# A change to a kernel

A Trainium2 kernel in raw Bass. Each change is traced through the code before it is run; then its result is given, and at the end why.

## The inputs

From the reference program:

~~~python
kernel_name = 'mk_flamingo_gated_d1_seqx_r4_4e4fe0'
~~~

The reference program's inputs, by name, type and shape:

~~~text
x: float32 [2, 1024, 256]
ctx_768: float32 [2, 64, 192]
g_xattn: float32 [1]
g_ffn: float32 [1]
L0_xattn_g_x: float32 [256]
L0_xattn_b_x: float32 [256]
L0_xattn_g_c: float32 [192]
L0_xattn_b_c: float32 [192]
L0_xattn_Wq: float32 [256, 1024]
L0_xattn_Wk: float32 [192, 1024]
L0_xattn_Wv: float32 [192, 1024]
L0_xattn_Wo: float32 [1024, 256]
L0_ffn_router_w: float32 [256, 8]
L0_ffn_router_b: float32 [8]
L0_ffn_w1: float32 [8, 256, 512]
L0_ffn_b1: float32 [8, 512]
L0_ffn_w2: float32 [8, 512, 256]
L0_ffn_b2: float32 [8, 256]
L0_ffn_sw1: float32 [2, 256, 512]
L0_ffn_sb1: float32 [2, 512]
L0_ffn_sw2: float32 [2, 512, 256]
L0_ffn_sb2: float32 [2, 256]
~~~

## The kernel

This version passes the check below. Parts that the changes do not touch are left out, as marked.

~~~python
import numpy as np
import concourse.bass as bass
from concourse import mybir
from contextlib import ExitStack
F32 = mybir.dt.float32
F32R = mybir.dt.float32r
I32 = mybir.dt.int32
U32 = mybir.dt.uint32
ALU = mybir.AluOpType
ACT = mybir.ActivationFunctionType
AX = mybir.AxisListType
P = 128
BATCH, SEQ, D = 2, 1024, 256
TOK = BATCH * SEQ
NT = TOK // P
TPB = SEQ // P
KD = D // P
# ... lines 18 to 21 left out
E, S, HID = 8, 2, 512
HC = HID // P
SHC = S * HC
TOPK = 2
SLOT_TILES = TOK * TOPK // P + E - 1
SLOTS = SLOT_TILES * P
SUB = 256
TPS = SUB // P
NSUB = TOK // SUB
EARLY = 6
PAIRS = SHC // 2
# ... lines 33 to 37 left out
GROUPS = ((0, 4), (4, 8), (8, NT))
LEAD = 4
ROW = D + 1
# ... lines 41 to 43 left out
def build(nc, x, ctx, g_xattn, g_ffn, g_x, b_x, g_c, b_c, Wq, Wk, Wv, Wo,
          router_w, router_b, w1, b1, w2, b2, sw1, sb1, sw2, sb2, out):
    st = ExitStack()
    with st:
# ... lines 48 to 54 left out
        y_tok = nc.dram_tensor("y_tok", [TOPK * TOK + SLOTS, D], F32, kind="Internal").ap()
        HT_WORDS, W_WORDS, SW_WORDS = SHC * SUB, E * HC * D, S * KD * HID
        AT_X = 0
        AT_COLS = AT_X + NT * D
        AT_Y = AT_COLS + 2 * KD * SUB
        AT_YT = AT_Y + NT * ROW
        AT_W = AT_YT + KD * TOK
        AT_SW = AT_W + 2 * W_WORDS
        AT_STEP = AT_SW + 4 * SW_WORDS
        AT_W2 = AT_STEP + 2 * SUB * 2 + 2 * HT_WORDS
        END = AT_W2 + W_WORDS
        assert AT_COLS + W_WORDS <= AT_YT + EARLY * KD * SUB
        ALIGN = 32
        origin = -(-nc.sbuf_base // ALIGN) * ALIGN
        sb("mapped", [P, END])
        def at_words(name, shape, word, dt=F32):
            return nc.alloc_sbuf_tensor_at(name, shape, dt, offset=origin + 4 * word)
        def split(name, shape, hi_word, lo_word):
            return (at_words(name + "_hi", shape, hi_word, F32R), at_words(name + "_lo", shape, lo_word, F32R))
        xs_all = at_words("xs_all", [P, NT, D], AT_X)
        y_all = at_words("y_all", [P, NT, ROW], AT_Y)
        yT = at_words("yT", [P, NT, KD, P], AT_YT)
        A_WORDS = BATCH * KD * HJ
        A = split("A", [P, BATCH, KD, HJ], AT_W, AT_W + A_WORDS)
        VW = split("VW", [P, BATCH, NPAIR, D], AT_W + 2 * A_WORDS, AT_W + 3 * A_WORDS)
        w1_raw = at_words("w1_raw", [P, E, KD, HID], AT_W)
        w1_s = split("w1", [P, E, KD, HID], AT_W + W_WORDS, AT_W)
        w2_raw = at_words("w2_raw", [P, E, HC, D], AT_W2)
        w2_s = split("w2", [P, E, HC, D], AT_COLS, AT_W2)
        sw_raw = at_words("sw_raw", [P, 2 * SW_WORDS], AT_SW + 2 * SW_WORDS)
        sw_s = split("sw", [P, 2 * SW_WORDS], AT_SW, AT_SW + 2 * SW_WORDS)
        sw1_s = [v[:, 0:SW_WORDS].rearrange("p (s k n) -> p s k n", s=S, k=KD) for v in sw_s]
        sw2_s = [v[:, SW_WORDS:].rearrange("p (m n) -> p m n", m=SHC) for v in sw_s]
        wk_sb = at_words("wk_sb", [P, KC, INNER], AT_Y)
        wv_sb = at_words("wv_sb", [P, KC, INNER], AT_Y + KC * INNER)
        wq_sb = at_words("wq_sb", [P, KD, INNER], AT_YT)
        wo_sb = at_words("wo_sb", [P, NPAIR, D], AT_YT + KD * INNER)
# ... lines 92 to 101 left out
        assert end <= AT_W + 4 * A_WORDS
        (Eb0, Eb1, half_sum, zbuf, xn_raw, xn_hi, xn_lo, pt_hi, pt_lo, ybuf, yTb, vbd), scratch = row_of(AT_STEP, [
            ("Eb0", [P, H, CTX], F32), ("Eb1", [P, H, CTX], F32), ("half_sum", [P, H, CTX // 2], F32),
            ("zbuf", [P, 2, D], F32), ("xn_raw", [P, 2, KD, P], F32), ("xn_hi", [P, 2, KD, P], F32R),
            ("xn_lo", [P, 2, KD, P], F32R), ("pt_hi", [P, NPAIR, P], F32R), ("pt_lo", [P, NPAIR, P], F32R),
            ("ybuf", [P, 2, D], F32), ("yTb", [P, 2, KD, P], F32), ("vbd", [P, NPAIR, BATCH, P], F32)])
        Eb = (Eb0, Eb1)
        NVEC, NCVEC = SHC + 2 * KD + E * HC, 2 * KC
        PADT, PADE = NT // 2, E // 2
        (zero_row, vec_rows, cvec_rows, b2_rows, st1, ones, before, iota_e_i, iota_tile_i, iota_slot_i, iota_e, iota_tile, iota_slot,
         oh, chosen, run_t0, run_t1, run_e0, run_e1, full_tile, tiles_e, start_e, tot, place, picked, pos_f, passed,
         emap_f, dif, ex, den), end = row_of(scratch, [
             ("zero_row", [P, ROW], F32), ("vec_rows", [NVEC, P], F32), ("cvec_rows", [NCVEC, CK], F32), ("b2_rows", [COPIES * GAP, D], F32),
             ("st1", [P, NT, 6], F32), ("ones", [P, P], F32),
             ("before", [P, P], F32),
             ("iota_e_i", [P, E], I32), ("iota_tile_i", [P, NT], I32), ("iota_slot_i", [P, SLOT_TILES], I32),
             ("iota_e", [P, E], F32), ("iota_tile", [P, NT], F32), ("iota_slot", [P, SLOT_TILES], F32),
             ("oh", [P, TOPK, NT, E], F32), ("chosen", [P, NT, E], F32),
# ... lines 120 to 132 left out
        early = shared_buffers("early", AT_COLS, AT_STEP)
        late = shared_buffers("late", AT_W + W_WORDS, AT_W + W_WORDS + 2 * KD * SUB)
# ... lines 135 to 167 left out
        emap = sb("emap", [P, SLOT_TILES], I32)
# ... lines 169 to 179 left out
        ld_sw, ld_w1, ld_w2 = (sem(n) for n in ("ld_sw", "ld_w1", "ld_w2"))
# ... lines 181 to 201 left out
        sw_hi_ready, sw_ready, w1_hi_ready, w1_ready, w2_hi_ready, w2_dve, w2_pool = (
            sem(n) for n in ("sw_hi_ready", "sw_ready", "w1_hi_ready", "w1_ready", "w2_hi_ready", "w2_dve", "w2_pool"))
        route, chosen_ready, count_psum, dif_ready, ex_ready, pos_ready, routed_all = (
            sem(n) for n in ("route", "chosen_ready", "count_psum", "dif_ready", "ex_ready", "pos_ready", "routed_all"))
        cols_hi, cols_ready, comb_ready, ct_psum, bias_hi, cur_ready, sh_psum, sh_raw, sh_hi, sh_lo, acc_psum, acc_free = (
            sem(n) for n in ("cols_hi", "cols_ready", "comb_ready", "ct_psum", "bias_hi", "cur_ready", "sh_psum", "sh_raw",
                             "sh_hi", "sh_lo", "acc_psum", "acc_free"))
        second_choice, scattered = sem("second_choice"), sem("scattered")
# ... lines 210 to 215 left out
        bias_psum, bias_added = sem("bias_psum"), sem("bias_added")
# ... lines 217 to 221 left out
        y_tok_tiles = y_tok[0:TOPK * TOK, :].rearrange("(k t p) d -> p k t d", k=TOPK, p=P)
        block = st.enter_context(nc.Block())
        def at(t):
            return bass.ds(t, 1)
        def peeled(t):
            return isinstance(t, int)
        STEPS = range(-LEAD, NT + 3)
        LOOP0, LOOP1 = LEAD, NT - LEAD
# ... lines 230 to 232 left out
        def attention(eng, step, before={}):
            for i in range(STEPS.start, LOOP0):
                if i in before:
                    before[i]()
                step(i, i % 2, lambda t: 0 <= t < NT, i)
            with eng.Fori(0, (LOOP1 - LOOP0) // 2) as j:
                for par in range(2):
                    step(LOOP0 + par + j * 2, par, lambda t: True, None)
            for i in range(LOOP1, STEPS.stop):
                if i in before:
# ... lines 243 to 273 stand in the diff
        def _(sp):
            sp.dma_start(ctx_sb[:, :], ctx.rearrange("b j c -> (b j) c")).then_inc(ld_ctx, 16)
            sp.dma_start(wk_sb[0:CK], Wk.rearrange("(k p) n -> p k n", p=CK)).then_inc(ld_k, 16)
# ... lines 277 to 296 left out
            sp.dma_start(x_slot_tiles.rearrange("s p d -> p s d"),
                         zero_row[:, :].unsqueeze(1).broadcast_to([P, SLOT_TILES, ROW])).then_inc(zero_filled, 16)
            sp.wait_ge(o_psum, NT)
            sp.dma_start(w1_raw[:, :, :, :], w1.rearrange("e (k p) n -> p e k n", p=P)).then_inc(ld_w1, 16)
# ... lines 301 to 303 left out
            sp.dma_start(w2_raw[:, :, :, :], w2.rearrange("e (m p) n -> p e m n", p=P)).then_inc(ld_w2, 16)
            sp.wait_ge(scattered, 16 * TOPK * NT)
            sp.wait_ge(sh_lo, EARLY * PAIRS)
# ... lines 307 to 316 left out
            sp.wait_ge(ye_psum, SLOT_TILES)
            sp.wait_ge(y_stored[0], 16 * ((SLOT_TILES + 1) // 2))
            sp.wait_ge(y_stored[1], 16 * (SLOT_TILES // 2))
# ... lines 320 to 323 left out
            with sp.Fori(0, NT // TPS) as t:
                sp.wait_ge(out_ready, t * TPS + TPS)
                tiles = bass.ds(t * TPS, TPS)
                sp.dma_start(out_rows[:, tiles, :], xs_all[:, tiles, :]).then_inc(out_stored, 16)
            sp.wait_ge(out_stored, 16 * NT // TPS)
        @block.gpsimd
        def _(pool):
# ... lines 331 to 346 left out
            nc.gpsimd.iota(iota_slot_i[:, :], [[1, SLOT_TILES]], base=0, channel_multiplier=0).then_inc(counters, 1)
            nc.gpsimd.iota(spare[:, :], [[P, SLOT_TILES]], base=TOPK * TOK, channel_multiplier=1).then_inc(counters, 1)
            nc.gpsimd.memset(comb_cur[:, :, :], 0.0).then_inc(counters, 1)
            nc.gpsimd.memset(zero_row[:, 0:D], 0.0).then_inc(zeros_ready, 1)
            nc.gpsimd.iota(zero_row[:, D:].bitcast(I32), [[1, 1]], base=TOPK * TOK + SLOTS, channel_multiplier=0
                           ).then_inc(zeros_ready, 1)
            def twice(group):
                first, end = GROUPS[group]
# ... lines 355 to 379 left out
            def step(i, par, has, fixed):
                q = 1 - par
                if has(i + 1):
                    pool.wait_ge(exp_ready, i + 2)
                    if fixed is None or i >= 0:
                        pool.wait_ge(sum_ready, i + 1)
                    nc.gpsimd.tensor_tensor(half_sum[:, :, :], Eb[q][:, :, 0:CTX // 2], Eb[q][:, :, CTX // 2:], ALU.add
                                            ).then_inc(half_ready, 1)
                if has(i - 1):
                    pool.wait_ge(mv2_ready, i)
                    nc.gpsimd.tensor_tensor(ve2[:, q:q + 1], mv2[:, q, 1:2], eps_col[:, :], ALU.add).then_inc(ve2_ready, 1)
                    pool.wait_ge(ve2_ready, i)
                    nc.gpsimd.tensor_tensor(r2[:, q:q + 1], ve2[:, q:q + 1], minus_half[:, 0:1], ALU.pow
                                            ).then_inc(r2_ready, 1)
                if has(i + 1):
                    pool.wait_ge(rcp_ready, i + 2)
                    for g in range(2):
                        heads = slice(g * H // 2, (g + 1) * H // 2)
                        nc.gpsimd.tensor_tensor(Eb[q][:, heads, :], Eb[q][:, heads, :],
                                                rinv[:, q, heads].unsqueeze(2).broadcast_to([P, H // 2, CTX]), ALU.mult
                                                ).then_inc(p_ready, 1)
                if has(i + 3):
                    pool.wait_ge(xn_hi_ready, i + 4)
                    nc.gpsimd.tensor_tensor(xn_lo[:, q, :, :], xn_raw[:, q, :, :], xn_hi[:, q, :, :].bitcast(F32),
                                            ALU.subtract).then_inc(xn_ready, 1)
                if fixed in SW_STEPS:
                    for n in SW_STEPS[fixed]:
                        piece = slice(n * SW_PIECE, (n + 1) * SW_PIECE)
                        pool.wait_ge(sw_hi_ready, n + 1)
                        nc.gpsimd.tensor_tensor(sw_s[1][:, piece], sw_raw[:, piece], sw_s[0][:, piece].bitcast(F32),
                                                ALU.subtract).then_inc(sw_ready, 1)
            (cols_h, cols_l), stage, (hT_h, hT_l) = early
            def columns_rest(c):
                pool.wait_ge(cols_hi, c + 1)
                nc.gpsimd.tensor_tensor(cols_l[:, :, :, :], yT[:, c * TPS:(c + 1) * TPS, :, :],
                                        cols_h[:, :, :, :].bitcast(F32), ALU.subtract).then_inc(cols_ready, 1)
            attention(pool, step, {-1: others, NT - 2: first_names, NT - 1: lambda: columns_rest(0)})
            for c in LATER:
                for j in range(PAIRS):
                    pool.wait_ge(sh_hi, c * PAIRS + j + 1)
                    pair = slice(2 * j, 2 * j + 2)
                    nc.gpsimd.tensor_tensor(hT_l[:, pair, :], stage[:, j % 2, :, :], hT_h[:, pair, :].bitcast(F32),
                                            ALU.subtract).then_inc(sh_lo, 1)
                columns_rest(c + 1)
# ... lines 424 to 426 left out
            for k in range(TOPK):
                if k:
                    pool.wait_ge(scattered, 16 * NT)
                    name_rows(k)
                pool.wait_ge(second_choice, k + 1)
# ... lines 432 to 439 stand in the diff
                pool.wait_ge(ye_ready, s + 1)
                nc.gpsimd.indirect_dma_start(y_tok, bass.IndirectOffsetOnAxis(ap=dest[:, s:s + 1], axis=0),
                                             ysl[:, s % 2, :], None).then_inc(y_stored[s % 2], 16)
        @block.scalar
        def _(act):
# ... lines 445 to 449 left out
            for v, n in ((sb1.rearrange("s (m p) -> (s m) p", p=P), SHC), (g_x.rearrange("(k p) -> k p", p=P), KD),
                         (b_x.rearrange("(k p) -> k p", p=P), KD), (b1.rearrange("e (m p) -> (e m) p", p=P), E * HC)):
# ... lines 452 to 455 left out
            nc.scalar.activation(cvec_col[:, :], bank[0][0:CK, 2 * P:2 * P + NCVEC], ACT.Copy).then_inc(cvec_ready, 1)
# ... lines 457 to 460 left out
            def blocks(dst, n, src, scale):
# ... lines 462 to 464 left out
                for a in range(2):
                    rows = slice(a * DH, (a + 1) * DH)
                    nc.scalar.activation(dst[rows, g * 4:(g + 1) * 4, :, a * CTX:(a + 1) * CTX], src[rows],
                                         ACT.Copy, scale=float(scale)).then_inc(kv_ready, 1)
# ... lines 469 to 472 left out
            nc.scalar.activation(vec_col[:, :], bank[7][:, 0:NVEC], ACT.Copy).then_inc(vec_ready, 1)
# ... lines 474 to 481 left out
            def values_out():
                for n in range(2):
                    blocks(vbd, 2 + n, bank[V_BANKS[n]], 1.0)
                for n, (b, c) in enumerate(VW_ORDER):
                    act.wait_ge(vw_psum, n + 1)
                    nc.scalar.activation(VW[0][:, b, c:c + 2, :],
                                         bank[VW_BANKS[n % len(VW_BANKS)]].rearrange("p (c n) -> p c n", c=2),
                                         ACT.Copy).then_inc(vw_hi, 1)
                act.wait_ge(ld_gate, 32)
                nc.scalar.activation(tg[:, :], gate[:, :], ACT.Tanh).then_inc(tg_ready, 1)
            def step(i, par, has, fixed):
# ... lines 493 to 504 left out
                if has(i + 3):
# ... lines 506 to 513 left out
                    nc.scalar.activation(xn_hi[:, q, :, :], xn_raw[:, q, :, :], ACT.Copy).then_inc(xn_hi_ready, 1)
# ... lines 515 to 520 left out
                if has(i - 1):
# ... lines 522 to 525 left out
                    nc.scalar.activation(yTb[:, q, :, :], src, ACT.Copy)
                    nc.scalar.activation(yT[:, at(i - 1), :, :].rearrange("p a k n -> p (a k) n"), src, ACT.Copy
                                         ).then_inc(yt_ready, 1)
                    nc.scalar.activation(y_all[:, at(i - 1), 0:D].rearrange("p a d -> p (a d)"), ybuf[:, q, :], ACT.Copy
                                         ).then_inc(y_kept, 1)
                if fixed in SW_STEPS:
                    act.wait_ge(ld_sw, 32)
                    for n in SW_STEPS[fixed]:
                        piece = slice(n * SW_PIECE, (n + 1) * SW_PIECE)
                        nc.scalar.activation(sw_s[0][:, piece], sw_raw[:, piece], ACT.Copy).then_inc(sw_hi_ready, 1)
            def columns(c, buffers):
                nc.scalar.activation(buffers[0][0][:, :, :, :], yT[:, bass.ds(c * TPS, TPS), :, :], ACT.Copy
                                     ).then_inc(cols_hi, 1)
            def shared(c, buffers, pairs=range(PAIRS)):
                _, stage, (hT_h, _) = buffers
                for j in pairs:
                    act.wait_ge(sh_psum, c * PAIRS + (j + 1))
                    if not (peeled(c) and c * PAIRS + j < 2):
                        act.wait_ge(sh_lo, c * PAIRS + (j - 1))
                    for u in range(2):
                        last = nc.scalar.activation(stage[:, j % 2, u, :], bank[2 + j][:, u * SUB:(u + 1) * SUB], ACT.Gelu,
                                                    bias=sb1_col[:, 2 * j + u:2 * j + u + 1])
                    last.then_inc(sh_raw, 1)
                    act.wait_ge(sh_raw, c * PAIRS + (j + 1))
                    nc.scalar.activation(hT_h[:, 2 * j:2 * j + 2, :], stage[:, j % 2, :, :], ACT.Copy).then_inc(sh_hi, 1)
            def first_columns():
                act.wait_ge(yt_ready, TPS)
                columns(0, early)
            attention(act, step, {-2: fold_out, -1: values_out, NT - 2: first_columns,
                                  NT: lambda: shared(0, early, HALVES[0]), NT + 1: lambda: shared(0, early, HALVES[1])})
            act.wait_ge(yt_ready, NT)
            columns(1, early)
            act.wait_ge(dif_ready, 1)
# ... lines 559 to 574 stand in the diff
                                     ).then_inc(xt_hi, 1)
            def output(s, par):
                act.wait_ge(ye_psum, s + 1)
# ... lines 578 to 584 stand in the diff
                    act.wait_ge(h_psum, SLOT_TILES)
                    columns(EARLY, late)
                if not peeled(s) or s >= 2:
                    output(s - 2, par)
                act.wait_ge(ht_psum, s + 1)
                act.wait_ge(b1_ready, s + 1)
                if not peeled(s) or s >= 1:
                    act.wait_ge(ht_lo, s)
                for m in range(HC):
                    last = nc.scalar.activation(hr[:, m, :], bank[4 + par][:, m * P:(m + 1) * P], ACT.Gelu,
                                                bias=b1_cur[:, par, m:m + 1])
# ... lines 596 to 608 stand in the diff
            shared(EARLY, late)
            for c in range(EARLY + 1, NSUB):
                columns(c, late)
                shared(c, late)
        @block.tensor
        def _(pe):
# ... lines 615 to 672 left out
            def step(i, par, has, fixed):
# ... lines 674 to 743 left out
            def hidden(c, buffers, pairs=range(PAIRS)):
                (cols_h, cols_l), _, _ = buffers
                pe.wait_ge(cols_ready, c + 1)
                for j in pairs:
                    if not peeled(c) or c >= 1:
                        pe.wait_ge(sh_raw, (c - 1) * PAIRS + (j + 1))
                    for u in range(2):
                        s, hc = (2 * j + u) // HC, (2 * j + u) % HC
                        n = 0
                        for w_part, x_part in ((sw1_s[0], cols_h), (sw1_s[1], cols_h), (sw1_s[0], cols_l)):
                            for k in range(KD):
                                last = nc.tensor.matmul(bank[2 + j][:, u * SUB:(u + 1) * SUB],
                                                        w_part[:, s, k, hc * P:(hc + 1) * P], x_part[:, :, k, :],
                                                        start=(n == 0), stop=(n == 3 * KD - 1))
                                n += 1
                    last.then_inc(sh_psum, 1)
            def bias_columns(c):
                pe.wait_ge(comb_ready, turn_of(c) + 1)
                for t in range(TPS):
                    last = nc.tensor.transpose(bank[0][0:COPIES * GAP, t * P:(t + 1) * P], comb_cur[:, t, :], ident[:, :])
                last.then_inc(ct_psum, 1)
            def bias_products(c, start, done):
                pe.wait_ge(cur_ready, turn_of(c) + 1)
                for t in range(TPS):
                    nc.tensor.matmul(bank[6 + t][:, 0:D], bias_w[:, t * P:(t + 1) * P], bias_rows[:, :], start=start, stop=True
                                     ).then_inc(done, 1)
            def project(c, buffers, with_bias=True):
                _, _, (hT_h, hT_l) = buffers
                def products(j, h_part, w_parts, start=False, stop=False):
                    for t in range(TPS):
                        for m in (2 * j, 2 * j + 1):
                            for w_part in w_parts:
                                last = nc.tensor.matmul(bank[6 + t][:, 0:D], h_part[:, m, t * P:(t + 1) * P], w_part[:, m, :],
                                                        start=start and m == 2 * j and w_part is w_parts[0],
                                                        stop=stop and m == 2 * j + 1)
                        if stop:
                            last.then_inc(acc_psum, 1)
                pe.wait_ge(acc_free, c * TPS + TPS)
                for j in range(PAIRS):
                    pe.wait_ge(sh_hi, c * PAIRS + (j + 1))
                    products(j, hT_h, sw2_s, start=(j == 0))
                    if j >= 1:
                        pe.wait_ge(sh_lo, c * PAIRS + j)
                        products(j - 1, hT_l, sw2_s[0:1])
                pe.wait_ge(sh_lo, c * PAIRS + PAIRS)
                products(PAIRS - 1, hT_l, sw2_s[0:1], stop=not with_bias)
                if with_bias:
                    bias_products(c, False, acc_psum)
            def hidden_first(half):
                pe.wait_ge(sw_ready, 8)
                hidden(0, early, HALVES[half])
            attention(pe, step, {-2: fold, -1: values, NT: lambda: hidden_first(0), NT + 1: lambda: hidden_first(1)})
            project(0, early, with_bias=False)
            pe.wait_ge(chosen_ready, 1)
            chosen_flat = chosen[:, :, :].rearrange("p t e -> p (t e)")
            nc.tensor.matmul(bank[0][:, 0:P], before[:, :], chosen_flat, start=True, stop=True)
# ... lines 800 to 819 stand in the diff
                    pe.wait_ge(xt_lo, s - 1)
# ... lines 821 to 828 stand in the diff
                n = 0
                for h_part, w_part in ((hr_hi, w2_s[0]), (hr_hi, w2_s[1]), (hr_lo, w2_s[0])):
                    for m in range(HC):
                        last = nc.tensor.matmul(bank[6 + par][:, 0:D], h_part[:, par, m, :],
                                                w_part[:, at(expert), m, :].rearrange("p e n -> p (e n)"),
# ... lines 834 to 841 stand in the diff
                n = 0
                for x_part, w_part in ((xsT_hi, w1_s[0]), (xsT_hi, w1_s[1]), (xsT_lo, w1_s[0])):
                    for k in range(KD):
                        last = nc.tensor.matmul(bank[2 + par][:, :], x_part[:, k, :],
                                                w_part[:, at(expert), k, :].rearrange("p e n -> p (e n)"),
                                                start=(n == 0), stop=(n == 3 * KD - 1))
                        n += 1
                last.then_inc(h_psum, 1)
                if not peeled(s) or s + 1 < SLOT_TILES:
# ... lines 851 to 859 stand in the diff
                for m in range(HC):
# ... lines 861 to 879 stand in the diff
            nc.vector.memset(b2_rows[:, :], 0.0).then_inc(rows_zeroed, 1)
            dve.wait_ge(ld_ctx, 16)
            nc.vector.bn_stats(stc[:, :], ctx_sb[:, :]).then_inc(cst_ready, 1)
# ... lines 883 to 885 left out
            nc.vector.tensor_scalar(cn[:, :], ctx_sb[:, :], mvc[:, 0:1], rc[:, 0:1], ALU.subtract, ALU.mult
                                    ).then_inc(cn_ready, 1)
            def statistics(first, end):
                for t in range(first, end):
# ... lines 890 to 892 left out
            def moments(first, end):
                for t in range(first, end):
# ... lines 895 to 903 left out
            def fold_rest():
                for n in range(8):
# ... lines 906 to 908 left out
                    part = [a[:, :, k, c * P:(c + 2) * P].rearrange("p b (c n) -> p c b n", c=2) for a in A]
                    nc.vector.tensor_tensor(part[1], bank[n % 4 + 1].rearrange("p (c b n) -> p c b n", c=2, b=BATCH),
                                            part[0].bitcast(F32), ALU.subtract).then_inc(fold_lo, 1)
                    statistics(GROUPS[1][0] + n, GROUPS[1][0] + n + 1)
                moments(*GROUPS[1])
            def values_rest():
                statistics(GROUPS[1][0] + 8, NT)
                moments(*GROUPS[2])
                for n, (b, c) in enumerate(VW_ORDER):
                    dve.wait_ge(vw_psum, n + 1)
                    dve.wait_ge(vw_hi, n + 1)
                    nc.vector.tensor_tensor(VW[1][:, b, c:c + 2, :],
                                            bank[VW_BANKS[n % len(VW_BANKS)]].rearrange("p (c n) -> p c n", c=2),
                                            VW[0][:, b, c:c + 2, :].bitcast(F32), ALU.subtract).then_inc(vw_lo, 1)
# ... lines 923 to 937 left out
            def step(i, par, has, fixed):
# ... lines 939 to 947 left out
                if has(i + 4):
# ... lines 949 to 953 left out
                    nc.vector.tensor_scalar(zbuf[:, par, :], xs_all[:, at(t), :].rearrange("p a d -> p (a d)"),
                                            mv1[:, at(t), 0:1].rearrange("p a d -> p (a d)"), r1[:, at(t)],
                                            ALU.subtract, ALU.mult).then_inc(z_ready, 1)
# ... lines 957 to 960 left out
                if has(i):
                    dve.wait_ge(pt_psum, i * 2 + 2)
                    dve.wait_ge(pt_hi_ready, i + 1)
                    nc.vector.tensor_tensor(pt_lo[:, :, :], psum[:, 6 * BANK:8 * BANK].rearrange("p (c n) -> p c n", c=NPAIR),
                                            pt_hi[:, :, :].bitcast(F32), ALU.subtract).then_inc(pt_lo_ready, 1)
# ... lines 966 to 992 left out
                if has(i + 2):
# ... lines 994 to 996 left out
                    nc.vector.tensor_tensor(Eb[par][:, :, :], scores, mx[:, par, :].unsqueeze(2).broadcast_to([P, H, CTX]),
                                            ALU.subtract).then_inc(sub_ready, 1)
# ... lines 999 to 1003 left out
            def columns_rest(c, buffers):
                cols_h, cols_l = buffers[0]
                dve.wait_ge(cols_hi, c + 1)
                nc.vector.tensor_tensor(cols_l[:, :, :, :], yT[:, bass.ds(c * TPS, TPS), :, :],
                                        cols_h[:, :, :, :].bitcast(F32), ALU.subtract).then_inc(cols_ready, 1)
            def hidden_rest(c, j, buffers):
                _, stage, (hT_h, hT_l) = buffers
                dve.wait_ge(sh_hi, c * PAIRS + (j + 1))
                pair = slice(2 * j, 2 * j + 2)
                nc.vector.tensor_tensor(hT_l[:, pair, :], stage[:, j % 2, :, :], hT_h[:, pair, :].bitcast(F32),
                                        ALU.subtract).then_inc(sh_lo, 1)
            def bias_weights(c):
                nc.vector.tensor_copy(
                    comb_cur[:, :, :].rearrange("p t (n e) -> p t n e", n=COPIES)[:, :, :, 0:BIAS_ROWS],
                    comb[:, bass.ds(c * TPS, TPS), :].unsqueeze(2).broadcast_to([P, TPS, COPIES, BIAS_ROWS])
                    ).then_inc(comb_ready, 1)
            def bias_split(c):
                dve.wait_ge(ct_psum, turn_of(c) + 1)
                nc.vector.tensor_copy(bias_w[:, :], bank[0][0:COPIES * GAP, 0:SUB]).then_inc(bias_hi, 1)
                dve.wait_ge(bias_hi, turn_of(c) + 1)
                r = slice(GAP, 2 * GAP)
                nc.vector.tensor_tensor(bias_w[r, :], bank[0][r, 0:SUB], bias_w[r, :].bitcast(F32), ALU.subtract
                                        ).then_inc(cur_ready, 1)
            def add_shared(c, t, done, there=acc_psum):
                dve.wait_ge(there, c * TPS + (t + 1))
                row = xs_all[:, at(c * TPS + t), :].rearrange("p a d -> p (a d)")
                nc.vector.scalar_tensor_tensor(row, bank[6 + t][:, 0:D], half_tg[:, 0:1], row, ALU.mult, ALU.add
                                               ).then_inc(done, 1)
# ... lines 1032 to 1038 left out
            nc.vector.tensor_tensor(dif[:, :], val[:, :, 1], val[:, :, 0], ALU.subtract).then_inc(dif_ready, 1)
# ... lines 1040 to 1067 left out
            link(nc.vector.tensor_tensor(start_e[:, :], ends, tiles_e[:, :], ALU.subtract))
            link(nc.vector.tensor_tensor(place[:, :, :], upto, tot[:, :, :], ALU.subtract))
# ... lines 1070 to 1077 left out
            link(nc.vector.tensor_tensor(passed[:, :, :], iota_slot[:, :].unsqueeze(2).broadcast_to([P, SLOT_TILES, E - 1]),
                                         ends[:, 0:E - 1].unsqueeze(1).broadcast_to([P, SLOT_TILES, E - 1]), ALU.is_ge))
            link(nc.vector.tensor_reduce(emap_f[:, :], passed[:, :, :], AX.X, ALU.add))
            link(nc.vector.tensor_copy(emap[:, :], emap_f[:, :]))
# ... lines 1082 to 1086 left out
            for k in range(TOPK):
                link(nc.vector.tensor_tensor(ohp[:, k, :, :], oh[:, k, :, :],
                                             prob[:, k, :].unsqueeze(2).broadcast_to([P, NT, E]), ALU.mult))
            link(nc.vector.memset(comb[:, :, :], 1.0))
            link(nc.vector.tensor_tensor(place[:, :, :], ohp[:, 0, :, :], ohp[:, 1, :, :], ALU.add))
            nc.vector.tensor_scalar(comb[:, :, 0:E], place[:, :, :], float(S), None, ALU.mult).then_inc(routed_all, 1)
# ... lines 1093 to 1118 stand in the diff
                nc.vector.tensor_tensor(xsT_lo[:, :, :], bank[par][:, 0:D].rearrange("p (k n) -> p k n", k=KD),
                                        xsT_hi[:, :, :].bitcast(F32), ALU.subtract).then_inc(xt_lo, 1)
            def hidden_left(s, par):
# ... lines 1122 to 1129 stand in the diff
                dve.wait_ge(h_psum, s + 1)
                nc.vector.tensor_copy(hs[:, :], bank[2 + par][:, :]).then_inc(h_ready, 1)
                if not peeled(s) or s + 1 < SLOT_TILES:
                    turned(s + 1, 1 - par)
                else:
# ... lines 1135 to 1150 stand in the diff
                    dve.wait_ge(y_loaded[t // GROUP_OUT], 16 * TOPK)
                dve.wait_ge(acc_free, min(t + 1, EARLY * TPS) + 2)
                row = xs_all[:, t, :]
                for k in range(TOPK):
                    if k:
                        dve.wait_ge(first_added, t + 1)
                    last = k == TOPK - 1 and t < LAST * TPS
# ... lines 1158 to 1161 left out
            for c in range(EARLY, NSUB):
                bias_weights(c)
                for j in range(PAIRS):
                    hidden_rest(c, j, late)
                    if j == 1:
                        bias_split(c)
# ... lines 1168 to 1170 left out
                if c < LAST:
                    columns_rest(c + 1, late)
                    for t in range(GROUP_OUT):
                        add_routed(t)
                else:
                    for t in range(GROUP_OUT + PAIRS * PER_PAIR, NT):
                        add_routed(t)
                    dve.wait_ge(both_added, TPS)
                for t in range(TPS):
                    add_shared(c, t, out_ready if c == LAST else acc_free)
# ... lines 1181 to 1198 left out
~~~

## The check

Each version is built for the chip and then run in the instruction-level simulator with its race detector on. The run must end, and the outputs must be finite and agree with the reference within bounds. A version can fail by a data race, a semaphore race, a deadlock, NaN or inf, wrong values, a read of memory that it has not written, or a refusal by the build. The simulator fills memory that was never written with NaN and refuses most reads of bytes that still belong to an earlier tile. The race detector takes semaphore waits and drains, with what follows from them, as order. Queue order serves between TensorE's matmuls and transposes, except in the row-tile case below; on another engine it does not order a compute instruction's write after an earlier compute instruction's read, whatever the distance. It also counts as data races, when nothing orders them, two engines on one PSUM bank and 32-partition quadrant, reads included; two matmuls from different row tiles of one tiling mode into one bank and quadrant; and two Pool instructions in which different Q7 cores both read or both write the same 16 partitions, the cores being counted from each operand's start partition. A wait on an engine's compute instruction covers its earlier compute instructions. Most reads of SBUF or PSUM bytes last written under another tensor's name are refused, padding included.

## Change 1, to the kernel above

~~~diff
--- before.py
+++ after.py
@@ -243,31 +243,39 @@
                     before[i]()
                 step(i, i % 2, lambda t: 0 <= t < NT, i)
         SW_PIECE = 2 * SW_WORDS // 8
-        SW_STEPS = {-2: (0, 1), -1: (2, 3), 0: (4,), 1: (5,), 2: (6,), 3: (7,)}
-        SPLIT_W1 = 2
-        W1_PER = E // (EARLY - SPLIT_W1)
+        SW_STEPS = {-2: (0, 1, 2, 3), LOOP1: (4,), LOOP1 + 1: (5,), LOOP1 + 2: (6,), LOOP1 + 3: (7,)}
+        SPLIT = 2
+        W1_FIRST, W1_PER = 2, (E - 2) // (EARLY - 2 - SPLIT)
+        W2_EARLY = range(5, 7)
+        W2_SPLIT = (*W2_EARLY, 7, 1, 2, 3, 4, 0)
+        W2_POOL, W2_DVE = (1, 3), (7, 2, 4, 0)
         LATER = (0, 1)
         HALVES = (range(0, PAIRS // 2), range(PAIRS // 2, PAIRS))
         def turn_of(c):
             return c - len(LATER) if not peeled(c) else EARLY - 1 - len(LATER) + c if c in LATER else c
-        def shared_early(eng, step, biases):
-            with eng.Fori(SPLIT_W1, EARLY - 1) as c:
-                step(c, early, more=True)
-            for c in LATER:
-                biases(c)
-            step(EARLY - 1, early, more=False)
+        def shared_early(eng, step, last):
+            step(SPLIT, slice(0, W1_FIRST), None)
+            with eng.Fori(SPLIT + 1, EARLY - 1) as c:
+                n = c - (SPLIT + 1)
+                step(c, bass.ds(n * W1_PER + W1_FIRST, W1_PER), n)
+            last()
         ROUTED0 = 5
         ROUTED1 = SLOT_TILES - 2
         UNROLL = 4
         assert (ROUTED1 - ROUTED0) % UNROLL == 0
-        def routed(eng, step):
+        def routed(eng, step, back=None):
+            def expert(t):
+                return None if back is None or peeled(t) and t < 0 else eng.value_load(emap[0:1, at(t)], min_val=0,
+                                                                                      max_val=E - 1)
             for s in range(ROUTED0):
-                step(s, s % 2)
+                step(s, s % 2, expert(s), expert(s - (back or 0)))
             with eng.Fori(0, (ROUTED1 - ROUTED0) // UNROLL) as j:
+                first = j * UNROLL + ROUTED0
+                found = [expert(first + (u - (back or 0))) for u in range(UNROLL + (back or 0))]
                 for u in range(UNROLL):
-                    step(j * UNROLL + (u + ROUTED0), (u + ROUTED0) % 2)
+                    step(j * UNROLL + (u + ROUTED0), (u + ROUTED0) % 2, found[u + (back or 0)], found[u])
             for s in range(ROUTED1, SLOT_TILES):
-                step(s, s % 2)
+                step(s, s % 2, expert(s), expert(s - (back or 0)))
         def tiles_before(s, par):
             return (s // 2) * 16 if peeled(s) else (s - par) * 8
         @block.sync
@@ -432,8 +440,8 @@
                 for t in range(NT):
                     nc.gpsimd.indirect_dma_start(x_slot, bass.IndirectOffsetOnAxis(ap=pos[:, k, t:t + 1], axis=0),
                                                  y_all[:, t, :], None).then_inc(scattered, 16)
-            for e in range(1, E, 2):
-                pool.wait_ge(w2_hi_ready, e + 1)
+            for e in W2_POOL:
+                pool.wait_ge(w2_hi_ready, W2_SPLIT.index(e) + 1)
                 nc.gpsimd.tensor_tensor(w2_s[1][:, e, :, :], w2_raw[:, e, :, :], w2_s[0][:, e, :, :].bitcast(F32),
                                         ALU.subtract).then_inc(w2_pool, 1)
             for s in range(SLOT_TILES):
@@ -559,16 +567,28 @@
             nc.scalar.activation(ex[:, :], dif[:, :], ACT.Exp).then_inc(ex_ready, 1)
             shared(1, early)
             columns(2, early)
-            def shared_step(c, buffers, more):
-                shared(c, buffers)
-                if more:
-                    columns(c + 1, buffers)
+            def shared_step(c, experts1, n):
+                shared(c, early)
+                columns(c + 1, early)
                 act.wait_ge(ld_w1, 16)
-                part = bass.ds((c - SPLIT_W1) * W1_PER, W1_PER)
-                nc.scalar.activation(w1_s[0][:, part, :, :], w1_raw[:, part, :, :], ACT.Copy).then_inc(w1_hi_ready, 1)
-            shared_early(act, shared_step, lambda c: None)
+                nc.scalar.activation(w1_s[0][:, experts1, :, :], w1_raw[:, experts1, :, :], ACT.Copy
+                                     ).then_inc(w1_hi_ready, 1)
+                if n is not None:
+                    act.wait_ge(ld_w2, 16)
+                    act.wait_ge(cols_ready, c + 1)
+                    w2_round(at(n + W2_EARLY.start))
             def w2_round(e):
                 nc.scalar.activation(w2_s[0][:, e, :, :], w2_raw[:, e, :, :], ACT.Copy).then_inc(w2_hi_ready, 1)
+            def last_early():
+                shared(EARLY - 1, early, HALVES[0])
+                act.wait_ge(cols_ready, EARLY)
+                act.wait_ge(scattered, 16 * TOPK * NT)
+                for e in W2_SPLIT[2:4]:
+                    w2_round(at(e))
+                shared(EARLY - 1, early, HALVES[1])
+                for e in W2_SPLIT[4:]:
+                    w2_round(at(e))
+            shared_early(act, shared_step, last_early)
             def turned(s, par):
                 act.wait_ge(xt_psum, s + 1)
                 nc.scalar.activation(xsT_hi[:, :, :], bank[par][:, 0:D].rearrange("p (k n) -> p k n", k=KD), ACT.Copy
@@ -578,7 +598,7 @@
                 if not peeled(s) or s >= 2:
                     act.wait_ge(y_stored[par], tiles_before(s, par))
                 nc.scalar.activation(ysl[:, par, :], bank[6 + par][:, 0:D], ACT.Copy).then_inc(ye_ready, 1)
-            def step(s, par):
+            def step(s, par, *_):
                 if not peeled(s) or s + 1 < SLOT_TILES:
                     turned(s + 1, 1 - par)
                 else:
@@ -596,13 +616,7 @@
                 last.then_inc(ht_raw, 1)
                 act.wait_ge(ht_raw, s + 1)
                 nc.scalar.activation(hr_hi[:, par, :, :], hr[:, :, :], ACT.Copy).then_inc(ht_hi, 1)
-            act.wait_ge(ld_w2, 16)
-            act.wait_ge(scattered, 16 * TOPK * NT)
-            for e in range(E // 2):
-                w2_round(e)
             turned(0, 0)
-            for e in range(E // 2, E):
-                w2_round(e)
             routed(act, step)
             for s in (SLOT_TILES - 2, SLOT_TILES - 1):
                 output(s, s % 2)
@@ -800,20 +814,26 @@
             nc.tensor.matmul(bank[1][:, 0:P], ones[:, :], chosen_flat, start=True, stop=True).then_inc(count_psum, 1)
             hidden(1, early)
             project(1, early, with_bias=False)
-            def shared_step(c, buffers, more):
+            def shared_step(c, *_, buffers=early):
                 hidden(c, buffers, HALVES[0])
                 bias_columns(c)
                 hidden(c, buffers, HALVES[1])
                 project(c, buffers)
-            def late_biases(c):
-                pe.wait_ge(acc_free, EARLY * TPS)
-                if c:
-                    pe.wait_ge(bias_added, c * TPS)
+            def last_early():
+                c = EARLY - 1
+                bias_columns(LATER[0])
+                hidden(c, early, HALVES[0])
+                pe.wait_ge(acc_free, c * TPS + TPS)
+                bias_products(LATER[0], True, bias_psum)
+                bias_columns(LATER[1])
+                hidden(c, early, HALVES[1])
+                pe.wait_ge(bias_added, TPS)
+                bias_products(LATER[1], True, bias_psum)
                 bias_columns(c)
-                bias_products(c, True, bias_psum)
+                pe.wait_ge(bias_added, 2 * TPS)
+                project(c, early)
             pe.wait_ge(b2_ready, 1)
-            shared_early(pe, shared_step, late_biases)
-            pe.wait_ge(bias_added, len(LATER) * TPS)
+            shared_early(pe, shared_step, last_early)
             def turn(s, par):
                 pe.wait_ge(xsl_loaded[par], tiles_before(s, par) + 16)
                 if not peeled(s) or s >= 2:
@@ -821,8 +841,7 @@
                 for k in range(KD):
                     last = nc.tensor.transpose(bank[par][:, k * P:(k + 1) * P], xsl[:, par, k * P:(k + 1) * P], ident[:, :])
                 last.then_inc(xt_psum, 1)
-            def give(s, par):
-                expert = pe.value_load(emap[0:1, at(s)], min_val=0, max_val=E - 1)
+            def give(s, par, expert):
                 pe.wait_ge(ht_lo, s + 1)
                 if not peeled(s) or s >= 2:
                     pe.wait_ge(ye_ready, s - 1)
@@ -834,8 +853,7 @@
                                                 start=(n == 0), stop=(n == 3 * HC - 1))
                         n += 1
                 last.then_inc(ye_psum, 1)
-            def step(s, par):
-                expert = pe.value_load(emap[0:1, at(s)], min_val=0, max_val=E - 1)
+            def step(s, par, expert, expert_before):
                 pe.wait_ge(xt_lo, s + 1)
                 if not peeled(s) or s >= 2:
                     pe.wait_ge(h_ready, s - 1)
@@ -851,9 +869,9 @@
                     turn(s + 1, 1 - par)
                 if not peeled(s) or s >= 2:
                     if peeled(s) and s == 2:
-                        pe.wait_ge(w2_dve, E // 2)
-                        pe.wait_ge(w2_pool, E // 2)
-                    give(s - 2, par)
+                        pe.wait_ge(w2_dve, len(W2_EARLY) + len(W2_DVE))
+                        pe.wait_ge(w2_pool, len(W2_POOL))
+                    give(s - 2, par, expert_before)
                 pe.wait_ge(h_ready, s + 1)
                 if not peeled(s) or s >= 2:
                     pe.wait_ge(ht_raw, s - 1)
@@ -861,19 +879,21 @@
                     last = nc.tensor.transpose(bank[4 + par][:, m * P:(m + 1) * P], hs[:, m * P:(m + 1) * P], ident[:, :])
                 last.then_inc(ht_psum, 1)
             turn(0, 0)
-            pe.wait_ge(w1_ready, EARLY - SPLIT_W1)
+            pe.wait_ge(w1_ready, EARLY - 1 - SPLIT)
             pe.wait_ge(sh_raw, EARLY * PAIRS)
             pe.wait_ge(acc_free, EARLY * TPS + 2)
-            routed(pe, step)
-            give(SLOT_TILES - 2, (SLOT_TILES - 2) % 2)
+            routed(pe, step, back=2)
+            def last_give(s):
+                give(s, s % 2, pe.value_load(emap[0:1, at(s)], min_val=0, max_val=E - 1))
+            last_give(SLOT_TILES - 2)
             hidden(EARLY, late, range(0, 1))
-            give(SLOT_TILES - 1, (SLOT_TILES - 1) % 2)
+            last_give(SLOT_TILES - 1)
             hidden(EARLY, late, range(1, PAIRS))
             bias_columns(EARLY)
             pe.wait_ge(ye_ready, SLOT_TILES)
             project(EARLY, late)
             for c in range(EARLY + 1, NSUB):
-                shared_step(c, late, False)
+                shared_step(c, buffers=late)
         @block.vector
         def _(dve):
             dve.sem_inc(acc_free, 2)
@@ -1093,26 +1113,46 @@
             dve.wait_ge(routed_all, 1)
             for t in range(TPS):
                 add_shared(1, t, acc_free)
-            def shared_step(c, buffers, more):
+            def w2_rest(e):
+                nc.vector.tensor_tensor(w2_s[1][:, e, :, :], w2_raw[:, e, :, :], w2_s[0][:, e, :, :].bitcast(F32),
+                                        ALU.subtract).then_inc(w2_dve, 1)
+            def shared_step(c, experts1, n):
                 bias_weights(c)
                 for j in range(PAIRS):
-                    hidden_rest(c, j, buffers)
+                    hidden_rest(c, j, early)
                     if j == 1:
                         bias_split(c)
-                if more:
-                    columns_rest(c + 1, buffers)
-                dve.wait_ge(w1_hi_ready, c - (SPLIT_W1 - 1))
-                part = bass.ds((c - SPLIT_W1) * W1_PER, W1_PER)
-                nc.vector.tensor_tensor(w1_s[1][:, part, :, :], w1_raw[:, part, :, :],
-                                        w1_s[0][:, part, :, :].bitcast(F32), ALU.subtract).then_inc(w1_ready, 1)
+                columns_rest(c + 1, early)
+                dve.wait_ge(w1_hi_ready, 1 if n is None else n + 2)
+                nc.vector.tensor_tensor(w1_s[1][:, experts1, :, :], w1_raw[:, experts1, :, :],
+                                        w1_s[0][:, experts1, :, :].bitcast(F32), ALU.subtract).then_inc(w1_ready, 1)
                 for t in range(TPS):
                     add_shared(c, t, acc_free)
-            def late_biases(c):
+                if n is not None:
+                    dve.wait_ge(w2_hi_ready, n + 1)
+                    w2_rest(at(n + W2_EARLY.start))
+            def last_early():
+                c = EARLY - 1
+                bias_weights(LATER[0])
+                bias_split(LATER[0])
+                bias_weights(LATER[1])
+                for j in HALVES[0]:
+                    hidden_rest(c, j, early)
+                for t in range(TPS):
+                    add_shared(LATER[0], t, bias_added, bias_psum)
+                bias_split(LATER[1])
                 bias_weights(c)
+                for j in HALVES[1]:
+                    hidden_rest(c, j, early)
+                for t in range(TPS):
+                    add_shared(LATER[1], t, bias_added, bias_psum)
                 bias_split(c)
+                for e in W2_DVE[:-1]:
+                    dve.wait_ge(w2_hi_ready, W2_SPLIT.index(e) + 1)
+                    w2_rest(at(e))
                 for t in range(TPS):
-                    add_shared(c, t, bias_added, bias_psum)
-            shared_early(dve, shared_step, late_biases)
+                    add_shared(c, t, acc_free)
+            shared_early(dve, shared_step, last_early)
             def turned(s, par):
                 dve.wait_ge(xt_hi, s + 1)
                 nc.vector.tensor_tensor(dest[:, at(s)], xsl[:, par, D:].bitcast(I32), spare[:, at(s)], ALU.min)
@@ -1122,8 +1162,7 @@
                 dve.wait_ge(ht_hi, s + 1)
                 nc.vector.tensor_tensor(hr_lo[:, par, :, :], hr[:, :, :], hr_hi[:, par, :, :].bitcast(F32), ALU.subtract
                                         ).then_inc(ht_lo, 1)
-            def step(s, par):
-                expert = dve.value_load(emap[0:1, at(s)], min_val=0, max_val=E - 1)
+            def step(s, par, expert, _):
                 if not peeled(s) or s >= 2:
                     dve.wait_ge(ht_raw, s - 1)
                 nc.vector.tensor_copy(b1_cur[:, par, :], b1_col[:, bass.ds(expert * HC, HC)]).then_inc(b1_ready, 1)
@@ -1135,16 +1174,11 @@
                     columns_rest(EARLY, late)
                 if not peeled(s) or s >= 1:
                     hidden_left(s - 1, 1 - par)
-            def w2_rest(e):
-                dve.wait_ge(w2_hi_ready, e + 1)
-                nc.vector.tensor_tensor(w2_s[1][:, e, :, :], w2_raw[:, e, :, :], w2_s[0][:, e, :, :].bitcast(F32),
-                                        ALU.subtract).then_inc(w2_dve, 1)
-            for e in range(0, E // 2, 2):
-                w2_rest(e)
             turned(0, 0)
-            for e in range(E // 2, E, 2):
-                w2_rest(e)
-            routed(dve, step)
+            for e in W2_DVE[-1:]:
+                dve.wait_ge(w2_hi_ready, W2_SPLIT.index(e) + 1)
+                w2_rest(at(e))
+            routed(dve, step, back=0)
             hidden_left(SLOT_TILES - 1, (SLOT_TILES - 1) % 2)
             def add_routed(t):
                 if t % GROUP_OUT == 0:
~~~

### Trace

1. Hunks in order, without judgement.
- H1: `SW_STEPS` remapped; `SPLIT`, `W1_FIRST`, `W1_PER`, `W2_EARLY`, `W2_SPLIT`, `W2_POOL`, `W2_DVE`; `shared_early` and `routed` rewritten (register loads from `emap`).
- H2: Pool makes w2_lo for experts 1 and 3 only.
- H3: ScalarE: w1 experts in 2+3+3; w2_hi of experts 5 and 6 inside the loop; `last_early` does 7, 1, then 2, 3, 4, 0.
- H4, H5: ScalarE `step` signature; the old `ld_w2`/`scattered` waits and rounds are removed from before the routed loop.
- H6: PE: late bias products interleaved with hidden(5); banks 0, 6, 7; `bias_psum`, `bias_added`, `acc_free`.
- H7, H8, H9, H10: PE `give`/`step` take expert registers; wait counts change.
- H11, H12, H13: VectorE mirror: w1_lo, w2_lo, `last_early`, `routed(dve, step, back=0)`.

2. SW pieces. LEAD=4 and NT=16 give LOOP1=12, so pieces go 0..3 at step -2 and 4..7 at steps 12..15. Steps 12..15 are peeled with `fixed=i`. Is any piece lost? Eight pieces in order 0..7 give `sw_hi_ready` 1..8, and Pool's `pool.wait_ge(sw_hi_ready, n + 1)` matches. PE's `pe.wait_ge(sw_ready, 8)` comes at NT, after step 15. This closes.

3. w1 counts. W1_PER = 6 // 2 = 3. c=2 takes experts 0..1, c=3 (n=0) takes 2..4, c=4 (n=1) takes 5..7. All eight are covered. `w1_hi_ready` reaches 1, 2, 3; VectorE waits 1, n+2=2, 3. `w1_ready` reaches 3 = EARLY-1-SPLIT. w1_lo lies over w1_raw, and VectorE writes it only after the ScalarE copy of the same experts. This closes.

4. w2 counts. ScalarE's order is 5, 6, 7, 1, 2, 3, 4, 0. Pool waits index(1)+1=4 and index(3)+1=6. VectorE waits 1 and 2 for experts 5 and 6, then 3, 5, 7 for 7, 2, 4, and 8 for 0. `w2_dve` totals 2+4=6 and `w2_pool` 2, as PE waits. Every expert is split once. This closes.

5. Late biases. turn_of(4)=2, turn_of(0)=3, turn_of(1)=4, turn_of(5)=5.
- Bank 0: does PE overwrite it before VectorE has read it? `bias_columns(0)` follows project(4), whose `cur_ready` wait is 3. `bias_columns(1)` follows bias_products(0), which waits `cur_ready` 4. `bias_columns(5)` follows the wait for 5. This closes.
- comb_cur: each `bias_weights` follows a `bias_split` that waited on `ct_psum` for the transposes reading the old contents.
- bias_w: bias_split(1) comes after add_shared(0), which waited `bias_psum` 1 and 2. bias_split(5) comes after `bias_psum` 3 and 4.
- Banks 6 and 7: `pe.wait_ge(acc_free, c * TPS + TPS)` asks 12. Supply is 2 initially plus 2 for each of chunks 0..4 = 12. The second product waits `bias_added` 2 and project(5) waits 4. This closes.

6. Deadlock question. VectorE waits first for bias_columns(0), which PE issues first. PE's hidden(5) needs `cols_ready` 6, given in VectorE's shared_step(4). ScalarE's first half then gives `sh_hi` 21 and 22, which VectorE answers with `sh_lo`. ScalarE's j=2 waits `sh_lo` 21, already given by hidden_rest(5, 0). Scattering by Pool precedes its w2 waits, so ScalarE's `scattered` wait does not depend on new w2 work. No cycle appears in the printed lines.

7. Registers. PE has back=2: within the unroll, `found` holds tiles first-2..first+3, and `found[u+2]`, `found[u]` are tiles s and s-2. VectorE has back=0: `found[u]` is s. The peeled PE loads at s=0, 1 give None for s-2, and `give` is not called there. This closes.

8. Destination of w2_hi. It starts at AT_COLS with 1024 words per expert (HC*D = 4*256). Offsets from AT_COLS:
- early columns: 0..1024 (2*KD*SUB = 1024).
- y_all: 1024..1024+16*257 = 1024..5136.
- yT: from 5136, 512 words per chunk: chunk 0 5136..5648, 1 ..6160, 2 ..6672, 3 ..7184, 4 ..7696, 5 ..8208.
- expert 5: 5120..6144; expert 6: 6144..7168; expert 7: 7168..8192; expert 0: 0..1024; experts 1..4: 1024..5120.

9. yT against these. Expert 5 at c=3 waits `act.wait_ge(cols_ready, c + 1)` = 4, so chunks 0..3 have been read; it touches 0 and 1. Expert 6 at c=4 waits 5 and touches chunks 1..3. Expert 7 waits 6 and touches chunks 3..5. Expert 0 overwrites the early columns after `shared(EARLY - 1, early, HALVES[1])`, whose `sh_psum` waits cover all hidden(5) matmuls. All of this closes.

10. Does expert 5 also meet y_all? 5120..5136 is y_all words 4096..4112. Tile 15 begins at 15*257 = 3855, so these are its elements 241..256: the last 15 features and the name column. The row is D+1 words, so y_all does not end at 5120 as a 256-word row would make it.

11. Who still reads those 16 words? Pool's `indirect_dma_start(x_slot, ..., y_all[:, t, :], None).then_inc(scattered, 16)` reads tile 15 for k=0 and k=1, and `name_rows(1)` rewrites names before the second pass. The second pass begins only after `pool.wait_ge(scattered, 16 * NT)` and `second_choice` 2. Its end is `scattered` = 16*TOPK*NT = 512.

12. What orders expert 5's write after that? ScalarE at c=3 waits `ld_w1` 16, `ld_w2` 16 and `cols_ready` 4, plus the shared-hidden semaphores. `cols_ready` 4 comes from VectorE's shared_step(2), which shows no wait on `scattered`. The removed `act.wait_ge(scattered, 16 * TOPK * NT)` stood before every w2 round; it now stands only in `last_early`, after experts 5 and 6. Could `ld_w2` imply it? SP issues the w2 load and only afterwards runs `sp.wait_ge(scattered, 16 * TOPK * NT)`. The three lines before the load are left out. The printed placement of the full wait gives no such order to the load. `routed_all` comes from VectorE arithmetic, not from DMA completion.

13. Could DMA issue order serve? The Trainium skill's DMA page says that the ordering a kernel author has is the completion semaphore, so here `scattered` at 512 is what would show ScalarE that the source of the last scatter has been read. Nothing printed carries that to ScalarE before expert 5. The write and the DMA read of the same SBUF bytes stay unordered; `name_rows(1)` is open to the same write.

14. Expert 6 starts at 6144, clear of y_all. Experts 7 and 1 to 4 follow the explicit `scattered` wait. Only expert 5 is exposed.

15. Weighing: counts, bias hand-offs, registers and progress all hold. The one fault is the 16-word overlap of w2_hi[5] with y_all tile 15 against the scatter DMA. A race detector would report it from the missing order even if the scatter happened to finish early; wrong token names or features would be only the consequence. The remaining doubt is an unseen wait ahead of the w2 load. The forecast is a data race between ScalarE's early expert-5 copy and the second scatter.

Verdict before the run: it fails with a data race (chance of passing: 17 in 100).

### Result

The version deadlocked.

~~~text
DeadlockException: Deadlock detected!
simulate(): machine quiescent with 19 timeline(s) still parked — deadlock:
  core 0 I-1172: parked on SemWait { wait: SyncWait { sync_type: semaphore, id: 203, ant_name: Some("sh_psum"), wait_mode: sem_ge_imm, wait_value: Some(11), wait_reg: None }, receive_overhead_ns: 4 }
  core 0 I-171: parked on SemWait { wait: SyncWait { sync_type: semaphore, id: 206, ant_name: Some("sh_lo"), wait_mode: sem_ge_imm, wait_value: Some(24), wait_reg: None }, receive_overhead_ns: 0 }
  core 0 I-2763: parked on SemWait { wait: SyncWait { sync_type: semaphore, id: 199, ant_name: Some("comb_ready"), wait_mode: sem_ge_imm, wait_value: Some(3), wait_reg: None }, receive_overhead_ns: 29 }
  core 0 I-5135: parked on SemWait { wait: SyncWait { sync_type: semaphore, id: 200, ant_name: Some("ct_psum"), wait_mode: sem_ge_imm, wait_value: Some(3), wait_reg: None }, receive_overhead_ns: 7 }
[cut]
~~~

## Trying a fix

ScalarE (`sh_psum` 11) waits for chunk 2, pair 2. PE is parked on `comb_ready` 3, so chunk 2's second half never starts; SP's `sh_lo` 24 and VectorE's `ct_psum` 3 are also parked. The list is cut. The new `step(SPLIT, slice(0, W1_FIRST), None)` passes integer 2, and `turn_of(2)` returns 2. As a loop value it gave 0. VectorE has made one `comb_ready` increment and waits in `bias_split(2)`; PE waits for a third before its transposes. Chunks 2 to 4 need turns 0 to 2 whether peeled or not. `turn_of` serves both engines, so it is the place. Separately, steps 10 to 12 found expert 5's copy over `y_all` unordered after the last scatter. No printed line orders it, so a `scattered` wait is added there.

~~~diff
--- before.py
+++ after.py
@@ -253,5 +253,7 @@
         HALVES = (range(0, PAIRS // 2), range(PAIRS // 2, PAIRS))
         def turn_of(c):
-            return c - len(LATER) if not peeled(c) else EARLY - 1 - len(LATER) + c if c in LATER else c
+            if not peeled(c) or c in range(SPLIT, EARLY - 1):
+                return c - len(LATER)
+            return EARLY - 1 - len(LATER) + c if c in LATER else c
         def shared_early(eng, step, last):
             step(SPLIT, slice(0, W1_FIRST), None)
@@ -577,4 +579,5 @@
                     act.wait_ge(ld_w2, 16)
                     act.wait_ge(cols_ready, c + 1)
+                    act.wait_ge(scattered, 16 * TOPK * NT)
                     w2_round(at(n + W2_EARLY.start))
             def w2_round(e):
~~~

Chunks 2, 3, 4, 0, 1, 5 now take turns 0 to 5, and chunks 6 and 7 keep 6 and 7, so every bias wait matches its supply. The `scattered` wait protects the 16 shared words; it could stall only if scattering needed later ScalarE work, which the printed lines do not show. The remaining risk is a race in the moved work that the early deadlock hid, or one resting on left-out lines. Chance of passing: 73 in 100.

The patched version passed the check.

The run confirms the turn numbers: with both hunks in, the deadlock is gone and no race is reported; the version was not run on a chip. The patch cures the hang. The `scattered` hunk was not tested alone. It gives up copying experts 5 and 6 while the last scatter runs. By the printed offsets, placing `w2_s[0]` 16 words higher would also start expert 5 just past `y_all`, since `AT_YT + EARLY * KD * SUB` leaves exactly that room.

## Why change 1 failed

The rule comes from the code and the message: a wait above every reachable increment never ends. Before the change, `eng.Fori(SPLIT_W1, EARLY - 1)` gave chunk 2 as a loop value, so `c - len(LATER)` made its turn 0. The Trainium skill's page on debugging hangs lists unsatisfiable semaphore waits as a cause of hangs, so a chip would hang too (not run).

For the overlap, the rule is that a compute write over a DMA's source must be ordered after that DMA's read, as by a wait on the DMA's completion count. The wait on `scattered` ahead of every w2 round supplied it before the change.

The trace in hindsight. Step 5 went wrong. It listed "turn_of(4)=2, turn_of(0)=3, turn_of(1)=4, turn_of(5)=5" and left out chunk 2, the early chunk whose call had changed from loop value to integer. Step 6's "No cycle appears" fails for the same reason: it started at the last early chunk, which is not reached. Step 15's "counts, bias hand-offs, registers and progress all hold" is false.

Step 15's "The one fault is the 16-word overlap" and the forecast of a data race are false as well: the run stopped in a deadlock that the trace did not name. The fault that the trace did name, in steps 10 to 13, has correct arithmetic: expert 5 at 5120 meets `y_all` up to 5136. No run shows the race, and the stop comes before ScalarE's first w2 copy. The patched version keeps the overlap of addresses and puts the `scattered` wait before expert 5's copy. Whether a left-out line already gave the order stays open.

To carry over. When a loop's first trip is peeled, evaluate every helper that branches on integer against loop value for that trip, and compare the resulting wait with the increments that can be made without that wait having passed.
